# A change to a kernel

A Trainium2 kernel in raw Bass. Each change is traced through the code before it is run; then its result is given, and at the end why.

## The inputs

From the reference program:

~~~python
kernel_name = 'mk_flamingo_gated_d4_seqx_r4_7c7bfb'
~~~

The reference program's inputs, by name, type and shape:

~~~text
x: float32 [4, 512, 256]
ctx_1024: float32 [4, 1024, 256]
mask_BxSxS2_bf1: bool [4, 512, 1024]
g_xattn: float32 [4]
g_ffn: float32 [4]
L0_xattn_wq: float32 [256, 256]
L0_xattn_bq: float32 [256]
L0_xattn_wk: float32 [256, 256]
L0_xattn_bk: float32 [256]
L0_xattn_wv: float32 [256, 256]
L0_xattn_bv: float32 [256]
L0_xattn_wo: float32 [256, 256]
L0_xattn_bo: float32 [256]
L0_ffn_w1: float32 [1024, 256]
L0_ffn_b1: float32 [1024]
L0_ffn_w2: float32 [256, 1024]
L0_ffn_b2: float32 [256]
L1_xattn_Wq: float32 [16, 256, 16]
L1_xattn_bq: float32 [16, 16]
L1_xattn_Wk: float32 [16, 256, 16]
L1_xattn_bk: float32 [16, 16]
L1_xattn_Wv: float32 [16, 256, 16]
L1_xattn_bv: float32 [16, 16]
L1_xattn_Wo: float32 [256, 256]
L1_xattn_bo: float32 [256]
L1_ffn_kernel: bfloat16 [256, 256]
L1_ffn_input_scale: float32 [1]
L1_ffn_kernel_scale: float32 [1]
L1_ffn_bias: bfloat16 [256]
L2_xattn_W: float32 [256, 256]
L2_xattn_b: float32 [256]
L2_ffn_W_r: float32 [256, 256]
L2_ffn_W_k: float32 [256, 256]
L2_ffn_W_v: float32 [256, 256]
L2_ffn_mu_r: float32 [256]
L2_ffn_mu_k: float32 [256]
L3_xattn_Wq: float32 [256, 256]
L3_xattn_bq: float32 [256]
L3_xattn_Wk: float32 [256, 256]
L3_xattn_bk: float32 [256]
L3_xattn_Wv: float32 [256, 256]
L3_xattn_bv: float32 [256]
L3_xattn_Wo: float32 [256, 256]
L3_xattn_bo: float32 [256]
L3_ffn_Wqkv: float32 [6, 256, 3072]
L3_ffn_q_scale: float32 [6, 64]
L3_ffn_k_scale: float32 [6, 64]
L3_ffn_Wo: float32 [6, 1024, 256]
L3_ffn_ln_g: float32 [6, 256]
L3_ffn_ln_b: float32 [6, 256]
L3_ffn_W1: float32 [6, 256, 1364]
L3_ffn_b1: float32 [6, 1364]
L3_ffn_W2: float32 [6, 682, 256]
L3_ffn_b2: float32 [6, 256]
~~~

## The kernel

This version passes the check below. Parts that the changes do not touch are left out, as marked.

~~~python
from contextlib import ExitStack
import numpy as np
import concourse.bass as bass
from concourse import mybir
ALU = mybir.AluOpType
ACT = mybir.ActivationFunctionType
AX = mybir.AxisListType
F32 = mybir.dt.float32
F32R = mybir.dt.float32r
BF16 = mybir.dt.bfloat16
FP8 = mybir.dt.float8e4
U8 = mybir.dt.uint8
I32 = mybir.dt.int32
P = 128
B, S, S2, D = 4, 512, 1024, 256
C = D // P
H = 16
HD = D // H
QT = S // P
KT = S2 // P
G4 = H // 4
FF0 = 1024 // P
PAD = 8
ROW = PAD + S
EPS = 1e-5
MASKED = -1e30
PIECE = S // 4
PAIRS = [(0, 0), (0, 1), (0, 2), (1, 0), (1, 1), (2, 0)]
STACK = len(PAIRS) * HD
DEPTH, LHD, WIN = 6, 64, 64
INNER = H * LHD
HID = int(D * 4 * 2 / 3)
HT = -(-HID // P)
VECS = {}
_n = 0
for _name, _w in (
    [("L0_bq", 2), ("L0_bk", 2), ("L0_bo", 2), ("L0_b1", FF0), ("L0_b2", 2),
     ("L1_bq", 2), ("L1_bk", 2), ("L1_bo", 2), ("L2_b", 2), ("mu_r", 2), ("mu_k", 2),
     ("L3_bq", 2), ("L3_bk", 2), ("L3_bo", 2), ("g_x", 4), ("g_f", 4), ("s_in", 1), ("s_k", 1)]
# ... lines 40 to 44 left out
N_VECS = _n
def bc(ap, axis, n):
    dims = [list(d) for d in ap.ap]
    return bass.AP(ap.tensor, ap.offset, dims[:axis] + [[0, n]] + dims[axis:])
class Order:
    def __init__(self, parts):
        self.parts, self.count, self.nth, self.place, self.now = list(parts), {}, {}, {}, 0
        for i, (stage, u) in enumerate(self.parts):
            assert (stage, u) not in self.nth, (stage, u)
            self.count[stage] = self.count.get(stage, 0) + 1
            self.nth[stage, u] = self.count[stage]
            self.place[stage, u] = i
    def walk(self):
        for self.now, (stage, u) in enumerate(self.parts):
            yield stage, u
    def at(self, stage, u):
        assert self.place[stage, u] <= self.now, (stage, u, self.parts[self.now])
        return self.nth[stage, u]
def plan(order, slots, opens, closes):
    free, held, got, turns = [(s, None) for s in slots], {}, {}, {}
    for p in order.parts:
        for key in opens(p):
            slot, before = free.pop(0)
            turns[slot] = turns.get(slot, 0) + 1
            got[key] = (slot, before, turns[slot])
            held[key] = slot
        for key, signal in closes(p):
            free.append((held.pop(key), (signal, order.nth[p])))
    assert not held, held
    return got
class Waiting:
    def __init__(self, engine):
        self.engine, self.met = engine, {}
    def wait_ge(self, sem, value):
        if self.met.get(sem.name, 0) < value:
            self.engine.wait_ge(sem, value)
            self.met[sem.name] = value
class Steps:
    def __init__(self, waits, sem):
        self.waits, self.sem, self.n = waits, sem, 0
    def __call__(self, instruction):
        self.n += 1
        instruction.then_inc(self.sem, 1)
    def join(self):
        self.waits.wait_ge(self.sem, self.n)
LAG = 20
UNITS = [(L, b) for L in (0, 1, 3) for b in range(B)]
GROUPS = [(L, b, g) for L, b in UNITS for g in range(G4)]
CHUNKS = [(0, 0, 512, C), (0, 512, 512, C), (1, 0, D, FF0)]
def first_order():
    turn = {}
    def put(t, *parts):
        turn.setdefault(t, []).extend(parts)
    for n in range(len(GROUPS)):
        u = GROUPS[n]
        put(16 * n - 12 if n > 2 else -1, ("st", u))
    for n, (L, b) in enumerate(UNITS):
        for i in range(64):
            g, h, qt = i // 16, i % 16 // 4, i % 4
            put(64 * n + i, ("M", (L, b, g, h, qt)))
            put(64 * n + i + LAG, ("E", (L, b, g, h, qt)))
        for g in range(G4):
            t = 64 * n + 16 * g
            if L == 1:
                put(t + 16, ("sha", (L, b, g)))
            put(t + 17, ("sh", (L, b, g)))
            for k in range(KT // 2):
                put(t + LAG + 4 * k + 5, ("PV", (L, b, g, k)))
            put(t + LAG + 19, ("T", (L, b, g)))
            for i in range(QT):
                put(t + LAG + 20 + i, ("R", (L, b, g, i)))
        for k in range(KT // 2):
            put(64 * n + LAG - 10 + 4 * k if n else -1, ("va", (L, b, k)))
        put(64 * n + LAG + 73, ("wo", (L, b, 0)))
        put(64 * n + LAG + 75, ("wo", (L, b, 1)))
        if L == 1:
            put(64 * n - 16, ("ml", (b, 0)), ("ml", (b, 1)))
            for i in range(4):
                put(64 * n - 4 + i, ("mc", (b, i)), ("ml", (b, i + 2)))
                put(64 * n + 7 + LAG + 4 * i - 20, ("mc", (b, 4 + i)), *([("ml", (b, 6 + i))] if i < 2 else []))
    def norm(L, b):
        return [[("ln1", (L, b))], [], [("ln2", (L, b))], [("ln3", (L, b))]]
    def project(L, b):
        u = (L, b)
        out = [[("cx", u)]] + norm(L, b)
        for j in range(7):
            out.append([("pj", (L, b, j))] * (j < 6) + [("pk", (L, b, j - 1))] * (j > 0))
        return out
    def forward0(b):
        return (norm("f0", b) + [[("f0a", (b, i)), ("f0a", (b, i + 1))] for i in range(0, FF0, 2)]
                + [[]] + [[("f0b", (b, m))] for m in range(C)])
    def forward1(b):
        return norm("f1", b) + [[("q1", (b, c))] for c in range(C)] + [[]] + [[("m1", (b, m))] for m in range(C)]
    def single(b):
        out = [[("xl", b)]] + norm("x2", b) + [[("ep", (b, m, n))] for m in range(C) for n in range(3)]
        out += [[("s2", (b, 0))], [], [("s3", (b, 0))]]
        for qt in range(QT):
            out += [[("t2", (b, qt))]]
            if qt + 1 < QT:
                out += [[("s2", (b, qt + 1))]]
            out += [[("v2", (b, qt))]]
            if qt + 1 < QT:
                out += [[("s3", (b, qt + 1))]]
        return out
    def forward2(b):
        return (norm("f2", b) + [[("mx", b)]] + [[("k2", (b, m))] for m in range(C)] + [[]]
                + [[(s, (b, m))] for m in range(C) for s in ("r2", "r3")])
    def last_norm(b):
        return [[("kp", b)]] + norm("n", b) + [[("cp", b)]]
    def middle(b):
        return forward1(b) + single(b) + forward2(b)
    loads = {2: [("wl", "L1_o")], 5: [("wl", "L2_ff"), ("wl", "L2_att"), ("qw", 0)], 6: [("wl", "L3_o")]}
    fill = {0: [[("bz", c)] for c in range(3)], 2: forward0(0), 3: forward0(1), 4: forward0(2), 5: forward0(3),
            6: middle(0), 7: middle(1), 8: middle(2), 9: middle(3), 10: last_norm(0), 11: last_norm(1)}
    put(-3, ("wl", "L0_att"), ("wl", "L0_o"), ("wl", "L0_ff"))
    turns = [(-3, x) for x in project(0, 0)]
    for n in range(len(UNITS)):
        if n + 1 < len(UNITS):
            t0 = 64 * n + LAG + 3
            L, b = UNITS[n + 1]
            if b == 0:
# ... lines 166 to 169 left out
        turns.append((64 * n + 63, loads.get(n, [])))
    turns += [(64 * 12 + LAG + 20, x) for b in (2, 3) for x in last_norm(b)]
    for t, x in turns:
        put(t, *x)
    return Order(p for t in sorted(turn) for p in turn[t])
def first_part(nc, a, at, s):
    tensor, vector, scalar, gpsimd, sync = nc.tensor, nc.vector, nc.scalar, nc.gpsimd, nc.sync
    PE, V, A, G, SP = at.PE, at.V, at.A, at.G, at.SP
    X, gates, vec, sm, psum, tokens = at.X, at.gates, at.vec, at.sm, at.psum, at.tokens
    ident, ident_b, ones_mean = at.ident, at.ident_b, at.ones_mean
    order = first_order()
    S_ = {name: s(name) for name in (
        "ln1_pe ln1_dve ln1_act ln2_pe ln2_dve ln2_pool ln3_pe ln3_dve half_set pj_pe pj_f pj_act pj_pool pk_act pk_pool va_pe va_dve mc_dve M_pe M_dve sha_dve "
        "sh_pe sh_dve E_pe E_act PV_pe T_act R_dve T_pool wo_pe wo_act wo_dve bz_abs bz_pe bz_mean bz_sign bz_dve bz_end "
        "f0a_pe f0a_act f0b_pe f0b_act f0b_dve qw_dve q1_dve m1_pe m1_dve ep_pe ep_act s2_pe s2_dve s2_act s3_dve t2_pe t2_act "
        "v2_pe v2_dve mx_dve k2_pe k2_dve k2_act r2_pe r2_dve r2_act r3_pe r3_dve cp_dve "
        "att_in wo_in ff_in l2ff_in l2att_in k8_in bias_in cx_in cx2_in ctok_in").split()}
    at.over = S_["cp_dve"]
    parts_out = [s(f"parts_out{i}") for i in range(3)]
    stack_in = [s(f"stack_in{i}") for i in range(3)]
    shift_in = [s(f"shift_in{i}") for i in range(4)]
    kept = [s(f"kept{b}") for b in range(B)]
    mask_in = [s(f"mask_in{i}") for i in range(2)]
    step = at.step
    with ExitStack() as p1:
        def psb(name, shape, dt=F32):
            return p1.enter_context(nc.sbuf_tensor(name, shape, dt))
        w_att = psb("w_att", [P, 7 * D])
        w_o = psb("w_o", [P, 2, G4 * D])
# ... lines 199 to 204 left out
        work = psb("work", [P, 3, S])
        parts = psb("parts", [P, 3, 3, S], BF16)
        stacks = [psb(f"stack{i}", [P, 3 * S2]) for i in range(3)]
        values = psb("values", [P, KT, H, 32])
        probs = psb("probs", [P, 6, 2, S])
        outs = psb("attn", [P, G4, S])
        maxes = psb("maxes", [P, 4, 48])
        shifts = psb("shifts", [16, 4, 2, P], BF16)
        masks_q = psb("mask_by_query", [P, QT * S2], BF16)
        masks_k = psb("mask_by_key", [P, KT * S], BF16)
        mask_u8 = psb("mask_u8", [P, 2, S2], U8)
        sums = psb("sums", [P, S])
        stat2 = psb("stat2", [P, 4])
        ln_stats = psb("ln_stats1", [P, 2, QT])
        minus_half = psb("minus_half1", [P, QT])
        added = psb("added", [P, S])
        q_dram = {u: nc.dram_tensor(f"q_parts{u[0]}{u[1]}", [D, 3, S], BF16).ap() for u in UNITS}
        k_dram = {u: nc.dram_tensor(f"k_parts{u[0]}{u[1]}", [D, 3, S2], BF16).ap() for u in UNITS}
        w_ff = arena[:, 0:4096]
        hidden = arena[:, 4096:8192].rearrange("p (k n) -> p k n", k=FF0)
        w3 = arena[:, 0:6 * D].rearrange("p (w c n) -> p w c n", w=3, c=C)
        eo = arena[:, 1536:3584].rearrange("p (c n) -> p c n", c=C)
        ex = arena[:, 3584:4608].rearrange("p (c n) -> p c n", c=C)
        ctok = arena[:, 4608:6656].rearrange("p (t n) -> p t n", t=KT)
        pr2 = arena[:, 6656:7680].rearrange("p (k n) -> p k n", k=2)
        pt2 = arena[:, 7680:8704].rearrange("p (k n) -> p k n", k=2)
        cx2 = arena[:, 6656:8704].rearrange("p (c n) -> p c n", c=C)
        mixed = arena[:, 1536:3584].rearrange("p (k n) -> p k n", k=4)
        kact = arena[:, 3584:4608].rearrange("p (k n) -> p k n", k=2)
        qwork = [arena[:, 4608 + i * S:4608 + (i + 1) * S] for i in range(4)]
        xq = arena[:, 6656:7424].bitcast(BF16).rearrange("p (c n) -> p c n", c=3)
# ... lines 236 to 239 left out
        wo = {L: w_o[:, i, :].rearrange("p (g n) -> p g n", g=G4) for L, i in ((0, 0), (1, 1), (3, 0))}
# ... lines 241 to 243 left out
        CLOSES = {"ln1": "ln1_dve", "ln2": "ln2_dve", "ln3": "ln3_dve", "pj": "pj_f", "va": "va_dve", "sh": "sh_dve", "wo": "wo_act", "bz": "bz_mean",
                  "f0a": "f0a_act", "f0b": "f0b_act", "m1": "m1_dve", "ep": "ep_act", "v2": "v2_dve", "k2": "k2_dve", "r2": "r2_dve",
                  "r3": "r3_dve"}
        PAIRED = {"M": "M_dve", "E": "E_act", "s2": "s2_act", "t2": "t2_act"}
        def leaves(p, table):
            return [(p, table[p[0]])] if p[0] in table else []
        def takes(p, table):
            return [p] if p[0] in table else []
        def work_opens(p):
            stage, u = p
            names = {"ln1": [("ln", u, i) for i in range(2)], "pj": [("f", u)], "bz": [("bz", u, i) for i in range(2)], "r2": [("sg", u)]}
            return names.get(stage, [])
        def work_closes(p):
            stage, u = p
            names = {"ln2": [(("ln", u, i), "ln2_pe") for i in range(2)], "pk": [(("f", u), "pk_pool")],
                     "bz": [(("bz", u, i), "bz_end") for i in range(2)], "r3": [(("sg", u), "r3_dve")]}
            return names.get(stage, [])
        one = plan(order, (6, 7),
                   lambda p: takes(p, CLOSES) + ([("acc", p[1][:3])] if p[0] == "PV" and p[1][3] == 0 else []),
                   lambda p: leaves(p, CLOSES) + ([(("acc", p[1]), "T_act")] if p[0] == "T" else []))
        two = plan(order, (0, 2, 4), lambda p: takes(p, PAIRED), lambda p: leaves(p, PAIRED))
        works = plan(order, range(3), work_opens, work_closes)
        def bank(key):
            return psum[:, one[key][0], :]
        def pair(key):
            return psum[:, two[key][0]:two[key][0] + 2, :]
        def buf(key):
            return work[:, works[key][0], :]
        def left(got, key, waits):
            before = got[key][1]
            if before:
                waits.wait_ge(S_[before[0]], before[1])
        at_ = order.at
        norms = [u for stage, u in order.parts if stage == "ln1"]
        def norm_left(L, b):
            if L in (0, 1, 3):
                return "pj_pe", "pj", (L, b, 1)
            return {"f0": ("f0a_pe", "f0a", (b, FF0 - 1)), "f1": ("q1_dve", "q1", (b, 1)), "x2": ("ep_pe", "ep", (b, 1, 2)),
                    "f2": ("mx_dve", "mx", b), "n": ("cp_dve", "cp", b)}[L]
        def x_after(L, b):
            return {0: None, "f0": ("wo_dve", "wo", (0, b, 1)), 1: ("f0b_dve", "f0b", (b, 1)), "f1": ("wo_dve", "wo", (1, b, 1)),
                    "x2": ("m1_dve", "m1", (b, 1)), "f2": ("v2_dve", "v2", (b, QT - 1)), 3: ("r3_dve", "r3", (b, 1)),
                    "n": ("wo_dve", "wo", (3, b, 1))}[L]
        JOBS = [("q", 0, 0), ("q", 1, 0), ("k", 0, 0), ("k", 0, 1), ("k", 1, 0), ("k", 1, 1)]
        group_of = {u: n for n, u in enumerate(GROUPS)}
        unit_of = {u: n for n, u in enumerate(UNITS)}
        STACK_DMAS = 16 * (2 * len(PAIRS) + 1)
        tile_of = lambda u: at_("E", u) - 1
        def ctx_tokens(n, of=cx):
            return [of[:, c, n * S:(n + 1) * S] for c in range(C)]
        def tensor_program():
            for stage, u in order.walk():
# ... lines 296 to 343 left out
                elif stage == "M":
                    L, b, g, h, qt = u
                    n = group_of[L, b, g]
                    PE.wait_ge(stack_in[n % 3], STACK_DMAS * (n // 3 + 1))
                    left(two, ("M", u), PE)
# ... lines 349 to 353 left out
                elif stage == "sh":
                    n = group_of[u]
                    if u[0] == 1:
                        PE.wait_ge(S_["sha_dve"], at_("sha", u))
# ... lines 358 to 361 left out
                elif stage == "E":
                    L, b, g, k2, h = u
                    n = group_of[L, b, g]
                    PE.wait_ge(shift_in[n % 4], 32 * (n // 4 + 1))
                    if L == 1:
# ... lines 367 to 381 left out
                    if k2 == 0:
                        left(one, acc, PE)
                    for i in range(2):
                        for h in range(4):
                            kt = 2 * k2 + i
                            pr = probs[:, tile_of((L, b, g, k2, h)) % 6, i, :]
                            ins = tensor.matmul(bank(acc)[32 * h:32 * h + 32, :], values[:, kt, 4 * g + h, :], pr,
                                                start=kt == 0, stop=kt == KT - 1)
                    ins.then_inc(S_["PV_pe"], 1)
                elif stage == "wo":
                    L, b, m = u
                    PE.wait_ge(S_["wo_in"], 16 * (1 + (0, 1, 3).index(L)))
                    PE.wait_ge(S_["T_pool"], at_("R", (L, b, 3, 3)) // QT)
                    left(one, ("wo", u), PE)
                    for g in range(G4):
                        ins = tensor.matmul(bank(("wo", u)), wo[L][:, g, m * P:(m + 1) * P], outs[:, g, :], start=g == 0, stop=g == G4 - 1)
                    ins.then_inc(S_["wo_pe"], 1)
                elif stage == "bz":
                    half, n0, n, nc_ = CHUNKS[u]
                    left(one, ("bz", u), PE)
                    for c in range(nc_):
                        PE.wait_ge(S_["bz_abs"], BZ[u] + c + 1)
                        tensor.matmul(bank(("bz", u))[:, 0:n], ones_mean[:, :], buf(("bz", u, 0))[:, 0:n],
                                      start=c == 0, stop=c == nc_ - 1).then_inc(S_["bz_pe"], 1)
                elif stage == "f0a":
# ... lines 407 to 509 left out
        def vector_program():
# ... lines 511 to 515 left out
            for stage, u in order.walk():
# ... lines 517 to 545 left out
                elif stage == "mc":
                    b, i = u
                    j = at_("mc", u) - 1
                    V.wait_ge(mask_in[j % 2], 16 * (j // 2 + 1))
                    if b and i < 4:
                        V.wait_ge(S_["M_dve"], at_("M", (1, b - 1, 3, 3, i)))
                    elif b:
# ... lines 553 to 556 left out
                elif stage == "M":
                    L, b, g, h, qt = u
                    n = group_of[L, b, g]
                    V.wait_ge(S_["M_pe"], at_("M", u))
                    if n > 3:
# ... lines 562 to 572 left out
                elif stage == "sha":
                    mx = maxes[:, group_of[u] % 4, :]
                    V.wait_ge(S_["M_dve"], at_("M", u + (3, 3)))
                    step(vector.tensor_scalar(mx[:, 16:32], mx[:, 0:16], 0.5 * MASKED, None, ALU.is_gt))
                    step.join()
                    step(vector.reciprocal(mx[:, 16:32], mx[:, 16:32]))
                    step.join()
                    step(vector.tensor_tensor(mx[:, 32:48], mx[:, 16:32], mx[:, 16:32], ALU.subtract))
                    step.join()
                    vector.tensor_tensor(mx[:, 0:16], mx[:, 0:16], mx[:, 32:48], ALU.add).then_inc(S_["sha_dve"], 1)
                elif stage == "sh":
                    n = group_of[u]
                    if n > 3:
                        V.wait_ge(shift_in[n % 4], 32 * (n // 4))
                    V.wait_ge(S_["sh_pe"], at_("sh", u))
                    ps = bank(("sh", u))[0:16, 0:P]
                    step(vector.tensor_scalar(shifts[:, n % 4, 0, :], ps, -1.0, None, ALU.mult))
                    step.join()
                    vector.scalar_tensor_tensor(out=shifts[:, n % 4, 1, :], in0=ps, scalar=-1.0, in1=shifts[:, n % 4, 0, :],
                                                op0=ALU.mult, op1=ALU.subtract).then_inc(S_["sh_dve"], 1)
                elif stage == "T":
                    L, b, g = u
                    V.wait_ge(S_["T_act"], at_("T", u))
                    if group_of[u]:
                        V.wait_ge(S_["T_pool"], group_of[u])
                    step(vector.stream_shuffle(sums[:, :], outs[:, g, :], [16 + i % 16 for i in range(32)]))
                elif stage == "R":
                    L, b, g, i = u
                    piece = sums[:, i * PIECE:(i + 1) * PIECE]
                    if i == 0:
                        step.join()
                    ins = vector.reciprocal(piece, piece)
                    if i == QT - 1:
                        ins.then_inc(S_["R_dve"], 1)
                elif stage == "wo":
                    L, b, m = u
                    V.wait_ge(S_["wo_act"], at_("wo", u))
                    vector.tensor_tensor(tokens(b, m), tokens(b, m), added[:, :], ALU.add).then_inc(S_["wo_dve"], 1)
                elif stage == "bz":
                    half, n0, n, nc_ = CHUNKS[u]
                    w = (w1, w2)[half]
                    ab, sg = buf(("bz", u, 0))[:, 0:n], buf(("bz", u, 1))[:, 0:n]
                    V.wait_ge(S_["bz_mean"], u + 1)
                    for c in range(nc_):
                        V.wait_ge(S_["bz_sign"], BZ[u] + c + 1)
                        step(vector.tensor_tensor(sg, sg, ab, ALU.mult))
                        step.join()
                        step(vector.tensor_tensor(sg, sg, w[:, c, n0:n0 + n], ALU.subtract))
                        step.join()
                        ins = vector.tensor_tensor(w[:, c, n0:n0 + n], w[:, c, n0:n0 + n], sg, ALU.add)
                        if c < nc_ - 1:
# ... lines 624 to 635 left out
                elif stage == "q1":
# ... lines 637 to 643 left out
                    step(vector.tensor_copy(xq[:, 2, :], xn[:, c, PAD:ROW]))
                    step.join()
                    quantize(xq[:, 2, :], xq[:, c, :], sm("inv_in"), qwork).then_inc(S_["q1_dve"], 1)
                elif stage == "m1":
# ... lines 648 to 651 left out
                    step(vector.tensor_scalar(yq[:, 0:S], bank(("m1", u)), sm("s_both"), None, ALU.mult))
                    step.join()
                    step(vector.tensor_scalar(yq[:, S:2 * S], yq[:, 0:S], bias_b[:, m:m + 1], None, ALU.add))
                    step.join()
                    vector.scalar_tensor_tensor(out=tokens(b, m), in0=yq[:, S:2 * S], scalar=gates[:, 5:6], in1=tokens(b, m),
                                                op0=ALU.mult, op1=ALU.add).then_inc(S_["m1_dve"], 1)
# ... lines 658 to 718 left out
        def scalar_program():
            for stage, u in order.walk():
# ... lines 721 to 750 left out
                elif stage == "T":
# ... lines 752 to 754 left out
                    if n > 3:
                        A.wait_ge(S_["wo_pe"], at_("wo", UNITS[n // 4 - 1] + (1,)))
                    scalar.activation(outs[:, g, :], bank(("acc", (L, b, g))), ACT.Copy).then_inc(S_["T_act"], 1)
                elif stage == "wo":
                    L, b, m = u
# ... lines 760 to 819 left out
        def added_left(waits):
            i = order.now
            for st, u in reversed(order.parts[:i]):
                if st in ("wo", "f0b"):
                    waits.wait_ge(S_[st + "_dve"], at_(st, u))
                    break
        def gpsimd_program():
            G.wait_ge(S_["half_set"], 1)
            for stage, u in order.walk():
                if stage == "ln2":
                    G.wait_ge(S_["ln2_dve"], at_("ln2", u))
                    gpsimd.tensor_tensor(ln_stats[:, 1, :], ln_stats[:, 0, :], minus_half[:, :], ALU.pow).then_inc(S_["ln2_pool"], 1)
                if stage == "pj":
                    i = at_("pj", u) - 1
                    f = buf(("f", u))
                    G.wait_ge(S_["pj_act"], at_("pj", u))
                    gpsimd.tensor_tensor(f, f, parts[:, i % 3, 0, :], ALU.subtract).then_inc(S_["pj_pool"], 1)
                elif stage == "pk":
                    i = at_("pj", u) - 1
                    G.wait_ge(S_["pk_act"], at_("pk", u))
                    gpsimd.tensor_tensor(parts[:, i % 3, 2, :], buf(("f", u)), parts[:, i % 3, 1, :],
                                         ALU.subtract).then_inc(S_["pk_pool"], 1)
                elif stage == "R" and u[3] == QT - 1:
                    L, b, g, i = u
                    n = group_of[L, b, g]
                    G.wait_ge(S_["R_dve"], n + 1)
                    gpsimd.tensor_tensor(outs[:, g, :], outs[:, g, :], sums[:, :], ALU.mult).then_inc(S_["T_pool"], 1)
        def sync_program():
            sync.dma_start(bias_b[:, :], a["L1f_bias"]).then_inc(S_["bias_in"], 16)
            sync.dma_start(w_ffb[:, :, :], a["L1f_w"]).then_inc(S_["k8_in"], 16)
            for stage, u in order.walk():
                if stage == "wl":
                    if u in ("L0_att", "L1_att", "L3_att"):
                        L = int(u[1])
                        if L:
                            done = (0, 3) if L == 1 else (1, 3)
                            SP.wait_ge(S_["pj_pe"], at_("pj", done + (5,)))
                            SP.wait_ge(S_["va_pe"], at_("va", done + (3,)))
                            SP.wait_ge(S_["va_dve"], at_("va", done + (3,)))
                        sync.dma_start(w_att[:, 0:6 * D], a[u][:, 0:6 * D]).then_inc(S_["att_in"], 16)
                        sync.dma_start(w_att[:, 6 * D:7 * D], a["bv"][:, (0, 1, None, 2)[L], :]).then_inc(S_["att_in"], 16)
                    elif u in ("L0_o", "L1_o", "L3_o"):
                        L = int(u[1])
                        if L == 3:
                            SP.wait_ge(S_["wo_pe"], at_("wo", (0, 3, 1)))
                        sync.dma_start(w_o[:, int(L == 1), :], a[f"L{L}_att"][:, 6 * D:10 * D]).then_inc(S_["wo_in"], 16)
                    elif u == "L0_ff":
                        sync.dma_start(w_ff, a[u]).then_inc(S_["ff_in"], 16)
                    elif u == "L2_ff":
                        SP.wait_ge(S_["f0b_pe"], 2 * B)
                        sync.dma_start(arena[:, 0:6 * D], a[u]).then_inc(S_["l2ff_in"], 16)
                    else:
                        sync.dma_start(l2_att[:, :], a[u]).then_inc(S_["l2att_in"], 16)
                elif stage == "cx":
                    b, n = u[1], unit_of[u]
                    if n:
                        SP.wait_ge(S_["va_pe"], at_("va", UNITS[n - 1] + (3,)))
                    for c in range(C):
                        sync.dma_start(cx[:, c, :], a["ctxT"][c * P:(c + 1) * P, b, :]).then_inc(S_["cx_in"], 16)
                elif stage == "pk":
# ... lines 880 to 882 left out
                    dram = (q_dram if kind == "q" else k_dram)[L, b]
                    SP.wait_ge(S_["pk_pool"], at_("pk", u))
                    sync.dma_start(dram[m * P:(m + 1) * P, :, n * S:(n + 1) * S], parts[:, i % 3, :, :]).then_inc(parts_out[i % 3], 16)
                elif stage == "st":
                    L, b, g = u
                    n = group_of[u]
                    for j in range(6):
                        i = at_("pj", (L, b, j)) - 1
                        SP.wait_ge(parts_out[i % 3], 16 * (i // 3 + 1))
                    if n > 2:
                        SP.wait_ge(S_["E_pe"], at_("E", GROUPS[n - 3] + (3, 3)))
                    k, q = kst[n % 3], qst[n % 3]
                    rows = slice(g * 4 * HD, (g + 1) * 4 * HD)
                    for i, (pq, pk) in enumerate(PAIRS):
                        sync.dma_start(q[i * HD:(i + 1) * HD, :, :], q_dram[L, b][rows, pq, :].rearrange(
                            "(h d) n -> d h n", d=HD)).then_inc(stack_in[n % 3], 16)
                        sync.dma_start(k[i * HD:(i + 1) * HD, :, :], k_dram[L, b][rows, pk, :].rearrange(
                            "(h d) n -> d h n", d=HD)).then_inc(stack_in[n % 3], 16)
                    sync.dma_start(k[STACK:STACK + 2, :, :], a["ones"].rearrange("r (h n) -> r h n", h=4)).then_inc(stack_in[n % 3], 16)
                elif stage == "sh":
                    n = group_of[u]
                    SP.wait_ge(S_["sh_dve"], at_("sh", u))
                    for i in range(2):
                        dst = qst[n % 3][STACK + i:STACK + i + 1, :, :].rearrange("r h (t q) -> r (h t) q", q=P)
                        sync.dma_start(dst, shifts[:, n % 4, i, :]).then_inc(shift_in[n % 4], 16)
                elif stage == "ml":
                    b, i = u
                    j = at_("ml", u) - 1
                    if j > 1:
                        SP.wait_ge(S_["mc_dve"], j - 1)
                    if i < 4:
                        src, dst = a["mask"][b, i * P:(i + 1) * P, :], mask_u8[:, j % 2, :]
                    else:
                        src = a["maskT"][b, 2 * (i - 4) * P:(2 * (i - 4) + 2) * P, :].rearrange("(t p) q -> p t q", p=P)
                        dst = mask_u8[:, j % 2, :].rearrange("p (t q) -> p t q", t=2)
                    sync.dma_start(dst, src).then_inc(mask_in[j % 2], 16)
                elif stage == "xl":
                    b = u
                    if b:
                        SP.wait_ge(S_["v2_pe"], at_("v2", (b - 1, QT - 1)))
                    SP.wait_ge(S_["q1_dve"], at_("q1", (b, 1)))
                    SP.wait_ge(S_["m1_dve"], at_("m1", (b, 1)))
                    for c in range(C):
                        sync.dma_start(cx2[:, c, :], a["ctxT"][c * P:(c + 1) * P, b, :]).then_inc(S_["cx2_in"], 16)
                    sync.dma_start(ctok, a["ctx"][b].rearrange("(t p) n -> p t n", p=P)).then_inc(S_["ctok_in"], 16)
                elif stage == "kp":
                    b = u
                    SP.wait_ge(S_["wo_dve"], at_("wo", (3, b, 1)))
                    for c in range(C):
                        sync.dma_start(at.x_kept[c * P:(c + 1) * P, b, :], tokens(b, c)).then_inc(kept[b], 16)
        BZ = [sum(CHUNKS[i][3] for i in range(n)) for n in range(len(CHUNKS))]
# ... lines 934 to 938 left out
QW = C * 3 * 4 * LHD
FW = C * 2 * HT * P + HT * D
COLS = 3 * 4 * LHD
STAGED = 512
HALF = LHD // 2
def weights_of(d, g, b):
    return d, 1 if b >= B // 2 and g < 2 else 0, g
def last_order():
    turn = {}
    def put(t, *parts):
        turn.setdefault(t, []).extend(parts)
    def load(t, step, name, chunks):
        for n, j in enumerate(chunks):
            put(t + n * step, ("lq", name + (j,)))
    units = [(d, g if h == 0 else 3 - g, 2 * h + b) for d in range(DEPTH) for h in range(2) for g in range(4) for b in range(2)]
    groups = list(dict.fromkeys(weights_of(*u) for u in units))
# ... lines 955 to 966 left out
        for stage, lag in (("qkv", 0), ("rot", 1), ("tr", 3), ("sc", 4), ("ex", 4), ("pt", 5), ("pv", 6), ("ot", 7)):
# ... lines 968 to 983 left out
def last_part(nc, a, at, s):
    tensor, vector, scalar, gpsimd, sync = nc.tensor, nc.vector, nc.scalar, nc.gpsimd, nc.sync
    PE, V, A, G, SP = at.PE, at.V, at.A, at.G, at.SP
# ... lines 987 to 989 left out
    S_ = {name: s(name) for name in (
# ... lines 991 to 995 left out
    step = at.step
    with ExitStack() as p2:
        def psb(name, shape, dt=F32):
            return p2.enter_context(nc.sbuf_tensor(name, shape, dt))
# ... lines 1000 to 1021 left out
        ONE = {"qkv": 2, "tr": 1, "pt": 1, "pv": 1, "ot": 1, "wo": 2, "fa": 1, "fb": 1, "fy": 1, "fh": 2, "fw": 1}
        LEAVES = {"qkv": ("qkv_dve", "qkv_act"), "tr": ("tr_act",), "pt": ("pt_act",), "pv": ("pv_dve",), "ot": ("ot_dve",), "wo": ("add_dve", "add_dve"),
                  "fa": ("fa_dve",), "fb": ("fb_dve",), "fy": ("fy_dve",)}
        ELSEWHERE = {"fh": [("fh", 0, "fh_act")], "fg": [("fh", 1, "fg_dve")], "fx": [("fw", 0, "fx_dve")]}
        def rest(stage, u):
            return stage in ("fh", "fg") and u[2] == HT - 1
        def banks_taken(p):
            return [p + (i,) for i in range(ONE.get(p[0], 0)) if i or not rest(*p)]
        def banks_left(p):
            return ([(p + (i,), sem) for i, sem in enumerate(LEAVES.get(p[0], ()))]
                    + [((st, p[1], i), sem) for st, i, sem in ELSEWHERE.get(p[0], []) if i or not rest(*p)])
        one = plan(order, (2, 3, 4, 5, 6, 7), banks_taken, banks_left)
        two = plan(order, (0,), lambda p: [p[1]] if p[0] == "sc" else [], lambda p: [(p[1], "ex_act")] if p[0] == "ex" else [])
        def use(slots, opens, closes):
            return plan(order, range(slots),
                        lambda p: [(k, p[1][:n]) for st, n, end, ks in opens if p[0] == st and p[1][n:] in end for k in ks],
                        lambda p: [((k, p[1][:n]), sem) for st, n, end, ks, sem in closes if p[0] == st and p[1][n:] in end for k in ks])
# ... lines 1039 to 1059 left out
        at_ = order.at
        def left(got, key, waits):
            before = got[key][1]
            if before:
                waits.wait_ge(S_[before[0]], before[1])
        def bank(key):
            return psum[:, one[key][0], :]
        def buf(*key):
            return work[:, work_at[key][0], :]
        def stat(name, u):
            return stats[:, stat_at[name, u][0], :]
        def loaded(key, j):
            return at_("lq", key + (j,))
        def chunk(u):
            kind, j = u[0], u[-1]
            if kind == "f":
                to = [w[:, j * STAGED:(j + 1) * STAGED] for w in (w12_hi, w12_lo)]
                return a["w12"][u[1]][:, j * STAGED:(j + 1) * STAGED], to
            src = a["quads"][u[1], u[3]]
            if kind == "q":
                to = [w[:, wqkv_at[u[1:4]][0], j * STAGED:(j + 1) * STAGED] for w in (wqkv_hi, wqkv_lo)]
                return src[:, j * STAGED:(j + 1) * STAGED], to
            return src[:, QW:QW + 2 * D], [w[:, wout_at[u[1:4]][0], :] for w in (wout_hi, wout_lo)]
        def three(ps, wh, wl, xh, xl, first, last, moving_weights=False):
            pairs = [(xh, wh), (xh, wl), (xl, wh)] if moving_weights else [(wh, xh), (wh, xl), (wl, xh)]
            for n, (l, r) in enumerate(pairs):
                ins = tensor.matmul(ps, l, r, start=first and n == 0, stop=last and n == 2)
            return ins
        def rows(i):
            return min(P, HID - i * P)
        def tok(tt):
            return slice(tt * P, (tt + 1) * P)
# ... lines 1092 to 1094 left out
        def scores(u):
            b0 = two[u][0]
            return psum[:, b0:b0 + 2, 0:2 * P].rearrange("p e (j n) -> p e j n", j=2)
        def soft(u):
            return small_stats[:, soft_at["soft", u][0], :]
        def window_keys(n, e, pair, w):
            even, odd = (w // 2, 4 + w // 2) if w % 2 == 0 else (w // 2, 5 + w // 2)
            part = keys[64 * e:64 * e + 64, n, pair, even * WIN:(even + 1) * WIN]
            dims = [list(d) for d in part.ap]
            return bass.AP(part.tensor, part.offset, [dims[0], [(odd - even) * WIN, 2], [1, WIN]])
        def with_one(ap, lo=0, hi=P):
            return ap[lo:hi, :, 0:LHD]
        def tensor_program():
# ... lines 1108 to 1302 left out
                        ins = vector.tensor_tensor(tokens(b, m), bank(("wo", u, m)), tokens(b, m), ALU.add)
# ... lines 1304 to 1427 left out
        def gpsimd_program():
            pool_step = Steps(G, at.pool_step)
            G.wait_ge(S_["zeroed"], 1)
            for stage, u in order.walk():
# ... lines 1432 to 1441 left out
                elif stage == "rot":
# ... lines 1443 to 1450 left out
                    k = t1[:, 4 * LHD:8 * LHD].rearrange("p (h d) -> p h d", h=4)
                    gpsimd.tensor_tensor(k, k, bc(st[:, 12:16], 2, LHD), ALU.mult).then_inc(S_["rot_pool"], 1)
                elif stage == "fa":
                    G.wait_ge(S_["fa_act"], at_("fa", u))
# ... lines 1455 to 1464 left out
        def sync_program():
            sync.dma_start(band[:, :, :, :], a["band"]).then_inc(S_["band_in"], 16)
            for stage, u in order.walk():
                if stage == "lq":
                    slot = stage_at["lq", u][0]
                    left(stage_at, ("lq", u), SP)
                    sync.dma_start(staged[:, slot, :], chunk(u)[0]).then_inc(staged_in[slot], 16)
                elif stage == "rt":
                    if u:
                        SP.wait_ge(S_["rt_dve"], u)
                    if u > 1:
                        SP.wait_ge(S_["qkv_dve"], at_("qkv", (u - 2, 0, B - 1, QT - 1)))
                    sync.dma_start(rotary[:, u % 2], a["rotary"]).then_inc(S_["rt_in"], 16)
                    sync.dma_start(scales[:, :, :], a["qk_scale"][u]).then_inc(S_["rt_in"], 16)
# ... lines 1479 to 1485 left out
def build(nc, a, out):
    ctx = ExitStack()
    with ctx:
        def s(name):
            return ctx.enter_context(nc.semaphore(name))
        def sb(name, shape, dt=F32):
            return ctx.enter_context(nc.sbuf_tensor(name, shape, dt))
        tensor, vector, scalar, gpsimd, sync = nc.tensor, nc.vector, nc.scalar, nc.gpsimd, nc.sync
        at = Shared()
        at.PE, at.V, at.A, at.G, at.SP = (Waiting(e) for e in (tensor, vector, scalar, gpsimd, sync))
        PE, V, A, G, SP = at.PE, at.V, at.A, at.G, at.SP
        at.vector_step, at.pool_step = s("vector_step"), s("pool_step")
        psum = ctx.enter_context(nc.psum_tensor("psum", [P, 8, 512], F32))
        X = sb("x_resid", [P, C, B, ROW])
# ... lines 1500 to 1505 left out
        x_kept = nc.dram_tensor("x_kept", [D, B, S], F32).ap()
        small_at, used = {}, [0]
        def vec(name, i=0):
            return vecs[:, VECS[name] + i:VECS[name] + i + 1]
        def vec2(name):
            return vecs[:, VECS[name]:VECS[name] + 2]
        def new(name, width):
            small_at[name] = used[0]
            used[0] += width
            return small[:, used[0] - width:used[0]]
        def sm(name, i=0):
            return small[:, small_at[name] + i:small_at[name] + i + 1]
        def tokens(b, c, shift=0):
            return X[:, c, b, PAD - shift:ROW - shift]
# ... lines 1520 to 1531 left out
        for L, gi in (("L0", 0), ("L1", 1), ("L3", 3)):
# ... lines 1533 to 1542 left out
        step = Steps(V, at.vector_step)
        at.X, at.gates, at.vec, at.sm, at.psum, at.tokens, at.step = X, gates, vec, sm, psum, tokens, step
# ... lines 1545 to 1552 left out
        with nc.sbuf_tensor("x_back", [P, C, B, S], F32) as back:
            SP.wait_ge(done, order.nth["fx", (DEPTH - 1, B - 1, C - 1)])
            for b in range(B):
                for c in range(C):
                    sync.dma_start(back[:, c, b, :], x_kept[c * P:(c + 1) * P, b, :]).then_inc(back_in[b], 16)
            for b in range(B):
# ... lines 1559 to 1563 left out
                ins.then_inc(final, 1)
                SP.wait_ge(final, b + 1)
                for c in range(C):
                    sync.dma_start(out[c * P:(c + 1) * P, b, :], back[:, c, b, :]).then_inc(out_written, 16)
            sync.wait_ge(out_written, 16 * C * B)
def _layout(x):
    n = x.shape[0] // P
    return np.ascontiguousarray(x.reshape(n, P, -1).transpose(1, 0, 2).reshape(P, -1))
def lay_out(i):
# ... lines 1573 to 1582 left out
    def att(L, wq, wk, wv, wo):
        wop = np.zeros((H, 32, D), np.float32)
        wop[:, :HD] = wo.reshape(H, HD, D)
        a[L] = np.ascontiguousarray(np.concatenate([_layout(wq), _layout(wk), _layout(wv), _layout(wop.reshape(H * 32, D))], 1))
# ... lines 1587 to 1602 left out
    for L in ("L0", "L1", "L3"):
# ... lines 1604 to 1633 left out
    a["band"] = np.ascontiguousarray(np.tile(tiles.transpose(2, 0, 1, 3), (2, 1, 1, 1))).astype(bf16)
# ... lines 1635 to 1637 left out
    wo = i["L3_ffn_Wo"].reshape(DEPTH, 4, 4 * LHD, D)
# ... lines 1639 to 1649 left out
def kernel(**inputs):
    import concourse.bacc as _bacc
    from concourse.bass_utils import run_bass_kernel_spmd as _run
    nc = _bacc.Bacc("TRN2", target_bir_lowering=False, num_devices=1)
    arrays = {f"in_{k}": v for k, v in lay_out(inputs).items()}
    aps = {k[3:]: nc.dram_tensor(k, v.shape, mybir.dt.from_np(v.dtype), kind="ExternalInput").ap() for k, v in arrays.items()}
    out = nc.dram_tensor("out_xT", (D, B, S), F32, kind="ExternalOutput").ap()
    build(nc, aps, out)
    r = _run(nc, [arrays], core_ids=[0])
    return np.ascontiguousarray(r.results[0]["out_xT"].transpose(1, 2, 0))
~~~

## The check

Each version is built for the chip and then run in the instruction-level simulator with its race detector on. The run must end, and the outputs must be finite and agree with the reference within bounds. A version can fail by a data race, a semaphore race, a deadlock, NaN or inf, wrong values, a read of memory that it has not written, or a refusal by the build. The simulator fills memory that was never written with NaN and refuses most reads of bytes that still belong to an earlier tile. The race detector takes semaphore waits and drains, with what follows from them, as order. Queue order serves between TensorE's matmuls and transposes, except in the row-tile case below; on another engine it does not order a compute instruction's write after an earlier compute instruction's read, whatever the distance. It also counts as data races, when nothing orders them, two engines on one PSUM bank and 32-partition quadrant, reads included; two matmuls from different row tiles of one tiling mode into one bank and quadrant; and two Pool instructions in which different Q7 cores both read or both write the same 16 partitions, the cores being counted from each operand's start partition. A wait on an engine's compute instruction covers its earlier compute instructions. Most reads of SBUF or PSUM bytes last written under another tensor's name are refused, padding included.

## Change 1, to the kernel above

~~~diff
--- before.py
+++ after.py
@@ -24,7 +24,6 @@
 ROW = PAD + S
 EPS = 1e-5
 MASKED = -1e30
-PIECE = S // 4
 PAIRS = [(0, 0), (0, 1), (0, 2), (1, 0), (1, 1), (2, 0)]
 STACK = len(PAIRS) * HD
 DEPTH, LHD, WIN = 6, 64, 64
@@ -110,13 +109,17 @@
             put(t + 17, ("sh", (L, b, g)))
             for k in range(KT // 2):
                 put(t + LAG + 4 * k + 5, ("PV", (L, b, g, k)))
-            put(t + LAG + 19, ("T", (L, b, g)))
-            for i in range(QT):
-                put(t + LAG + 20 + i, ("R", (L, b, g, i)))
+            put(t + LAG + 18, ("T", (L, b, g)))
+            put(t + LAG + 18, ("Ta", (L, b, g)))
+            put(t + LAG + 20, ("Tb", (L, b, g)))
+            put(t + LAG + 21, ("R", (L, b, g)))
+            put(t + LAG + 21, ("Rc", (L, b, g)))
+            put(t + LAG + 23, ("Rd", (L, b, g)))
+            put(t + LAG + 24, ("Rp", (L, b, g)))
         for k in range(KT // 2):
             put(64 * n + LAG - 10 + 4 * k if n else -1, ("va", (L, b, k)))
-        put(64 * n + LAG + 73, ("wo", (L, b, 0)))
-        put(64 * n + LAG + 75, ("wo", (L, b, 1)))
+        put(64 * n + LAG + 74, ("wo", (L, b, 0)))
+        put(64 * n + LAG + 76, ("wo", (L, b, 1)))
         if L == 1:
             put(64 * n - 16, ("ml", (b, 0)), ("ml", (b, 1)))
             for i in range(4):
@@ -183,6 +186,7 @@
         "sh_pe sh_dve E_pe E_act PV_pe T_act R_dve T_pool wo_pe wo_act wo_dve bz_abs bz_pe bz_mean bz_sign bz_dve bz_end "
         "f0a_pe f0a_act f0b_pe f0b_act f0b_dve qw_dve q1_dve m1_pe m1_dve ep_pe ep_act s2_pe s2_dve s2_act s3_dve t2_pe t2_act "
         "v2_pe v2_dve mx_dve k2_pe k2_dve k2_act r2_pe r2_dve r2_act r3_pe r3_dve cp_dve "
+        "sums_moved scales_moved "
         "att_in wo_in ff_in l2ff_in l2att_in k8_in bias_in cx_in cx2_in ctok_in").split()}
     at.over = S_["cp_dve"]
     parts_out = [s(f"parts_out{i}") for i in range(3)]
@@ -214,12 +218,15 @@
         masks_k = psb("mask_by_key", [P, KT * S], BF16)
         mask_u8 = psb("mask_u8", [P, 2, S2], U8)
         sums = psb("sums", [P, S])
+        few_sums = psb("few_sums", [P, 2, HD])
         stat2 = psb("stat2", [P, 4])
         ln_stats = psb("ln_stats1", [P, 2, QT])
         minus_half = psb("minus_half1", [P, QT])
         added = psb("added", [P, S])
         q_dram = {u: nc.dram_tensor(f"q_parts{u[0]}{u[1]}", [D, 3, S], BF16).ap() for u in UNITS}
         k_dram = {u: nc.dram_tensor(f"k_parts{u[0]}{u[1]}", [D, 3, S2], BF16).ap() for u in UNITS}
+        sums_dram = [nc.dram_tensor(f"sums_of_heads{i}", [4, S], F32).ap() for i in range(2)]
+        scales_dram = [nc.dram_tensor(f"scales_of_heads{i}", [4, S], F32).ap() for i in range(2)]
         w_ff = arena[:, 0:4096]
         hidden = arena[:, 4096:8192].rearrange("p (k n) -> p k n", k=FF0)
         w3 = arena[:, 0:6 * D].rearrange("p (w c n) -> p w c n", w=3, c=C)
@@ -391,7 +398,7 @@
                 elif stage == "wo":
                     L, b, m = u
                     PE.wait_ge(S_["wo_in"], 16 * (1 + (0, 1, 3).index(L)))
-                    PE.wait_ge(S_["T_pool"], at_("R", (L, b, 3, 3)) // QT)
+                    PE.wait_ge(S_["T_pool"], at_("Rp", (L, b, 3)))
                     left(one, ("wo", u), PE)
                     for g in range(G4):
                         ins = tensor.matmul(bank(("wo", u)), wo[L][:, g, m * P:(m + 1) * P], outs[:, g, :], start=g == 0, stop=g == G4 - 1)
@@ -590,20 +597,10 @@
                     step.join()
                     vector.scalar_tensor_tensor(out=shifts[:, n % 4, 1, :], in0=ps, scalar=-1.0, in1=shifts[:, n % 4, 0, :],
                                                 op0=ALU.mult, op1=ALU.subtract).then_inc(S_["sh_dve"], 1)
-                elif stage == "T":
-                    L, b, g = u
-                    V.wait_ge(S_["T_act"], at_("T", u))
-                    if group_of[u]:
-                        V.wait_ge(S_["T_pool"], group_of[u])
-                    step(vector.stream_shuffle(sums[:, :], outs[:, g, :], [16 + i % 16 for i in range(32)]))
                 elif stage == "R":
-                    L, b, g, i = u
-                    piece = sums[:, i * PIECE:(i + 1) * PIECE]
-                    if i == 0:
-                        step.join()
-                    ins = vector.reciprocal(piece, piece)
-                    if i == QT - 1:
-                        ins.then_inc(S_["R_dve"], 1)
+                    sm_ = few_sums[:, group_of[u] % 2, :]
+                    V.wait_ge(S_["sums_moved"], 32 * at_("Tb", u))
+                    vector.reciprocal(sm_, sm_).then_inc(S_["R_dve"], 1)
                 elif stage == "wo":
                     L, b, m = u
                     V.wait_ge(S_["wo_act"], at_("wo", u))
@@ -839,10 +836,9 @@
                     G.wait_ge(S_["pk_act"], at_("pk", u))
                     gpsimd.tensor_tensor(parts[:, i % 3, 2, :], buf(("f", u)), parts[:, i % 3, 1, :],
                                          ALU.subtract).then_inc(S_["pk_pool"], 1)
-                elif stage == "R" and u[3] == QT - 1:
-                    L, b, g, i = u
-                    n = group_of[L, b, g]
-                    G.wait_ge(S_["R_dve"], n + 1)
+                elif stage == "Rp":
+                    L, b, g = u
+                    G.wait_ge(S_["scales_moved"], 32 * at_("Rd", u))
                     gpsimd.tensor_tensor(outs[:, g, :], outs[:, g, :], sums[:, :], ALU.mult).then_inc(S_["T_pool"], 1)
         def sync_program():
             sync.dma_start(bias_b[:, :], a["L1f_bias"]).then_inc(S_["bias_in"], 16)
@@ -905,6 +901,24 @@
                     for i in range(2):
                         dst = qst[n % 3][STACK + i:STACK + i + 1, :, :].rearrange("r h (t q) -> r (h t) q", q=P)
                         sync.dma_start(dst, shifts[:, n % 4, i, :]).then_inc(shift_in[n % 4], 16)
+                elif stage == "Ta":
+                    n = group_of[u]
+                    SP.wait_ge(S_["T_act"], at_("T", u))
+                    sync.dma_start(sums_dram[n % 2], outs[HD:P:2 * HD, u[2], :]).then_inc(S_["sums_moved"], 16)
+                elif stage == "Tb":
+                    n = group_of[u]
+                    SP.wait_ge(S_["sums_moved"], 32 * at_("Ta", u) - 16)
+                    sync.dma_start(few_sums[:, n % 2, :], sums_dram[n % 2].rearrange("h (a c) -> (h a) c", c=HD)).then_inc(S_["sums_moved"], 16)
+                elif stage == "Rc":
+                    n = group_of[u]
+                    SP.wait_ge(S_["R_dve"], at_("R", u))
+                    if n:
+                        SP.wait_ge(S_["T_pool"], n)
+                    sync.dma_start(scales_dram[n % 2].rearrange("h (a c) -> (h a) c", c=HD), few_sums[:, n % 2, :]).then_inc(S_["scales_moved"], 16)
+                elif stage == "Rd":
+                    n = group_of[u]
+                    SP.wait_ge(S_["scales_moved"], 32 * at_("Rc", u) - 16)
+                    sync.dma_start(sums[:, :], bc(scales_dram[n % 2], 1, 2 * HD)).then_inc(S_["scales_moved"], 16)
                 elif stage == "ml":
                     b, i = u
                     j = at_("ml", u) - 1
~~~

### Trace

1. The diff, hunk by hunk.
   - `PIECE` goes.
   - In `first_order`, T moves from t+39 to t+38. The four R parts become Ta (t+38), Tb (+40), R (+41), Rc (+41), Rd (+43), Rp (+44). `wo` moves from 64n+93/95 to 64n+94/96.
   - Semaphores `sums_moved` and `scales_moved` are added.
   - `few_sums` [128, 2, 16] fp32 is added (128 bytes per partition), with two pairs of DRAM buffers [4, 512].
   - PE's `wo` waits `T_pool` for Rp.
   - VectorE loses the T shuffle, its step and its waits on `T_act` and `T_pool`. R becomes one reciprocal on `few_sums`.
   - Pool's multiply waits `scales_moved` instead of `R_dve`.
   - SP gains four DMAs per group.

2. Shapes. HD = 256/16 = 16. `outs[HD:P:2 * HD, u[2], :]` takes partitions 16, 48, 80, 112, so it is [4, 512], as is `sums_dram`. `"h (a c) -> (h a) c"` with c=16 gives 4·32 = 128 rows of 16, matching `few_sums[:, n % 2, :]`. Partition stepping is in dim 0, where the Trainium skill (DMA page) says partitions are taken from. The one-row step rule is stated for compute engines only, and this is a DMA.

3. Is the broadcast legal and right? `bc(scales_dram[n % 2], 1, 2 * HD)` has dims [512,4],[0,32],[1,512], so 4×32×512 = 65536 elements, against `sums[:, :]` at 128×512 = 65536. Flattened, partition 32h+r receives row h, which is the head's quadrant layout of `bank(acc)[32 * h:32 * h + 32, :]`. A repeated source is allowed by the DMA page; only a repeated destination is a hazard. The ranks differ, 3 against 2. The existing shift DMA also pairs unlike ranks ([1,16,128] with [16,128]), but there the extra dim has size 1, so it does not settle this fully. No printed line refuses a split of the outer dim; the point remains a residual doubt about the builder.

4. Are the values the same? The old mask `[16 + i % 16 ...]` gave lane i the sum from lane 16+i%16. Every value row of a head needs that head's same softmax denominator, so rows 16 to 31 must agree for the original to be right, and row 16 suffices. The filling of `values` is left out. Rows 16–31 of the product meet zero weights, because `wop` is zero past HD. The reciprocal is elementwise, so making it in the 128×16 layout changes nothing.

5. Semaphore `sums_moved`. For group n, k=n+1: Ta brings the total to 32k−16, Tb to 32k. Tb waits 32k−16, exactly everything issued before it: 16 for k=1, 48 for k=2, 1520 for k=48. R waits 32k. Could Ta of group k+1 supply part of that count while Tb k is still landing? The DMA page warns of exactly this. SP's order is Ta k, Tb k, Rc k, Rd k, then Ta k+1 at t+54. Rc holds SP on `R_dve >= k`, and that increment follows VectorE's wait. Ta k+1 therefore cannot start early, which closes it.

6. Semaphore `scales_moved`. Rd waits 32k−16, again all that is issued. Rp waits 32k. Rc k+1 has n=k and does `SP.wait_ge(S_["T_pool"], n)`, so Rp k has finished before further increments are issued. No foreign increment can meet either wait.

7. Write-after-read.
   - `sums`: Rd for n overwrites what Rp n−1 read; Rc, ahead of it on SP, waited `T_pool` n.
   - `few_sums` slot: Tb n overwrites what Rc n−2 read. SP waited `scales_moved` in Rd n−2 for that Rc, and did so earlier in its stream. R n−2 came before that.
   - `sums_dram`: Ta n overwrites what Tb n−2 read. Tb n−1's wait on 32n−16 includes Tb n−2.
   - `scales_dram`: Rc n overwrites what Rd n−2 read; `T_pool` n follows Rp n−2, which waited for that Rd.
   All four are ordered by completion semaphores, not by queue order.

8. `outs`. ACT's T increments `T_act`; Ta waits `at_("T", u)`, and T is placed just ahead of Ta in the same turn. Pool overwrites `outs[:, g, :]` only after `scales_moved`, which follows Rc, R, Tb and hence Ta's full increment. The next unit's T waits `wo_pe` of the previous unit, and `wo` waited Rp of group 3. Thus neither the strided DMA read nor Pool's write collides with ACT. Pool's operands are all in SBUF and start at partition 0.

9. Does removal of VectorE's waits expose anything printed? VectorE no longer writes `sums` or reads `outs`, so `T_act` and the `T_pool` guard have no remaining use there. Its R is fed by `sums_moved`. The removed `step` call and `step.join()` leave together, and the counter stays consistent. Pool's link to VectorE survives through Rc's `R_dve` wait. VectorE's knowledge of Pool now trails by about a group; printed users such as `work` go through `left`. Unprinted lines in `vector_program` and `scalar_program` cannot be judged.

10. Deadlock and order assertions.
   - Last PV is t+37, T t+38; R precedes Rc at t+41; Rd +43, Rp +44.
   - For g=3, Rp stands at 64n+92 and `wo` at 94.
   - T of the next unit's g=0 is at 64n+102, after `wo` at 96, so `at_("wo", ...)` holds.
   - The last `wo` is 704+96 = 800, before the final norms at 808.
   - A middle consumer: forward0(0) in fill 2 is far beyond wo(0,0,1) at 96.
   - Every new wait names an earlier part, so no cycle appears.
   - Rc's `T_pool` n needs Rp n−1 at t+28, which is earlier.

11. PSUM plan and limits. An acc slot is held from t+25 to t+38, and the next opens at t+41. One of banks 6 and 7 stays available for the momentary users, and `left` follows the recomputed plan. Two semaphores bring the first part to about 93 against the 256 on the core, of which some are reserved; last_part's are left out. 128 bytes more SBUF is small.

12. First reads and the end. `sums` is wholly written by Rd before Rp, `few_sums` by Tb before R, and both DRAM buffers before their readers. `at.over` on `cp_dve` comes after wo(3,b,1), whose chain includes all these DMAs, so later reuse of the space is covered.

13. Weighing. No fault follows from the printed lines. The riskiest new accesses are the shared DMA counts and the broadcast into `sums`. The first is closed by Rc's waits on `R_dve` and `T_pool`; the second rests on matching element order, with a small doubt whether the builder accepts 4×32×512 against 128×512. The forecast is a pass.

Verdict before the run: it passes the check (chance of passing: 80 in 100).

### Result

The version passed the check. It also gave the right result on a Trainium2 chip.

## Why change 1 passed

A near version failed with a semaphore race:

~~~text
SemaphoreRace: SP (I-15895) increments semaphore 174:scales_moved from 64 to 80 and is not ordered after Pool (I-15340)'s wait for it >= 64, which can be met by SP (I-15872) (incremented it to 64) and also by this update: on hardware the wait may pass after either.
~~~

From that version to this one:

~~~diff
--- before.py
+++ after.py
@@ -25,5 +25,4 @@
 EPS = 1e-5
 MASKED = -1e30
-PIECE = S // 4
 PAIRS = [(0, 0), (0, 1), (0, 2), (1, 0), (1, 1), (2, 0)]
 STACK = len(PAIRS) * HD
@@ -914,10 +913,10 @@
                     n = group_of[u]
                     SP.wait_ge(S_["R_dve"], at_("R", u))
+                    if n:
+                        SP.wait_ge(S_["T_pool"], n)
                     sync.dma_start(scales_dram[n % 2].rearrange("h (a c) -> (h a) c", c=HD), few_sums[:, n % 2, :]).then_inc(S_["scales_moved"], 16)
                 elif stage == "Rd":
                     n = group_of[u]
                     SP.wait_ge(S_["scales_moved"], 32 * at_("Rc", u) - 16)
-                    if n:
-                        SP.wait_ge(S_["T_pool"], n)
                     sync.dma_start(sums[:, :], bc(scales_dram[n % 2], 1, 2 * HD)).then_inc(S_["scales_moved"], 16)
                 elif stage == "ml":
~~~

The easiest place to break is `scales_moved`: two DMAs per group raise it, and Pool waits on it. Pool's wait for group n is `32 * at_("Rd", u)`, or 32(n+1).

In this version Rc runs `SP.wait_ge(S_["T_pool"], n)` before its DMA. `T_pool` reaches n only when Pool's multiply for group n−1 has finished, which follows that group's wait. No Rc of a later group can therefore raise the count while Pool is still waiting.

The near version had that wait in Rd, after Rc's DMA. Its message fits: group 1's Rd takes the count to 64 and Pool waits for 64. Group 2's Rc, held only by `R_dve`, takes it from 64 to 80 without being ordered after Pool's wait. The wait in Rd still protected the overwrite of `sums`, but not the count.

The deciding rule is in the message: an update that could also meet a wait must be ordered after it, or after the increments that the wait counted. The Trainium skill's DMA page gives the reason: a DMA's 16 increments arrive separately, so a later DMA's can fill the count of one not fully landed. No chip run of the near version is shown; this version gave the right result on a chip.

`sums_moved` holds because Rc's `R_dve` wait keeps the next group's Ta behind VectorE's wait.

The trace in hindsight. The forecast was right, and by the real cause. Step 6 decided it: it quotes Rc's `SP.wait_ge(S_["T_pool"], n)` and concludes that Rp k has finished before further increments are issued. Step 5 does the same for `sums_moved` through `R_dve`.

One sentence of step 11 is false: "Two semaphores bring the first part to about 93". The printed name list holds 79 with the two new ones, and the indexed lists add 3+3+4+4+2 = 16, so the first part has 95; 93 is the count before the change.

The result settles step 3's doubt about 4×32×512 against 128×512: the build took it and the values were right. It also supports step 4's inference that row 16 suffices, which rested on the left-out filling of `values`.

To carry over. When two DMAs raise one semaphore that another engine waits on, check that the next round's first DMA, not only its second, is issued after that engine has passed its wait, or after the increments which that wait counts have landed. A wait that protects just the overwritten buffer may stand too late to protect the count.
